# A change to a kernel

A Trainium2 kernel in raw Bass. Each change is traced through the code before it is run; then its result is given, and at the end why.

## The inputs

From the reference program:

~~~python
kernel_name = 'mk_decoder_preln_d1_seqx_r8_5c9738'
~~~

The reference program's inputs, by name, type and shape:

~~~text
x: float32 [4, 512, 128]
ctx_1024: float32 [4, 77, 128]
L0_attn_Wu: float32 [256, 128]
L0_attn_bu: float32 [256]
L0_attn_Wv: float32 [256, 128]
L0_attn_bv: float32 [256]
L0_attn_Wo: float32 [128, 256]
L0_attn_bo: float32 [128]
L0_attn_zero: float32 [8, 1]
L0_attn_pos: float32 [8, 255]
L0_xattn_Wq: float32 [128, 16, 64]
L0_xattn_Wk: float32 [128, 16, 64]
L0_xattn_Wv: float32 [128, 16, 64]
L0_xattn_Wo: float32 [16, 64, 128]
L0_xattn_proj: float32 [128, 64]
L0_ffn_router_w: float32 [8, 128]
L0_ffn_w_gate: float32 [8, 256, 128]
L0_ffn_w_up: float32 [8, 256, 128]
L0_ffn_w_down: float32 [8, 128, 256]
~~~

## The kernel

This version passes the check below. Parts that the changes do not touch are left out, as marked.

~~~python
import concourse.bass as bass
from concourse import mybir
from contextlib import ExitStack
F32 = mybir.dt.float32
F32R = mybir.dt.float32r
BF16 = mybir.dt.bfloat16
I32 = mybir.dt.int32
U32 = mybir.dt.uint32
ALU = mybir.AluOpType
ACT = mybir.ActivationFunctionType
AX = mybir.AxisListType
P = 128
NB = 4
POS = 512
TPB = POS // P
TILES = NB * TPB
# ... lines 17 to 19 left out
H, DH, M = 16, 64, 128
HA = P + 2
G = 4
NG = H // G
UNITS = H // 2
LAG = 3
E, HID = 8, 256
TOKENS = NB * POS
TOPK = 2
CAP = TOKENS
ROW = P + 2
PAD_ROW = E * CAP
BLOCKS = 40
RING = 8
EARLY = 2 * RING
LATE = BLOCKS - EARLY
# ... lines 36 to 39 left out
RATIO = float(M) ** -0.5
NO_DEST = TOPK * TOKENS
def decoder_kernel(nc, x, ctxT, wuv, bu, bv, woaT, bo, coef, wkv, wqo, projT, router, wgu, wd,
                   out, xs, ys):
    with ExitStack() as ctx:
# ... lines 45 to 48 left out
        X = sb("X", [P, TILES, P])
        y2T_hi = sb("y2T_hi", [P, NB, POS], F32R)
        y2T_lo = sb("y2T_lo", [P, NB, POS], F32R)
        feat_hi = sb("feat_hi", [P, H * M], F32R)
        feat_lo = sb("feat_lo", [P, H * M], F32R)
        kvw_hi = sb("kvw_hi", [P, NB, H * HA], F32R)
        kvw_lo = sb("kvw_lo", [P, NB, H * HA], F32R)
# ... lines 56 to 66 left out
        iota_e = sb("iota_e", [P, E])
        tri = sb("tri", [P, E, E])
        before = sb("before", [P, P], BF16)
        ones_bf = sb("ones_bf", [P, P], BF16)
        dest = sb("dest", [P, NB, TOPK, TPB], I32)
        seq = sb("seq", [1, LATE])
        pad_row = sb("pad_row", [P, ROW])
        base = sb("base", [P, E])
        table = sb("table", [1, BLOCKS], I32)
        word_of = sb("word_of", [1, BLOCKS // RING], I32)
        shifts = sb("shifts", [1, BLOCKS // RING, RING])
        with ExitStack() as first:
            def sa(name, shape, dt=F32):
                return sb(name, shape, dt, first)
# ... lines 81 to 88 left out
            wkv_sb = sa("wkv_sb", [P, H, P])
            wqo_sb = sa("wqo_sb", [P, H, P])
            wvo_hi = sa("wvo_hi", [P, H * P], F32R)
            wvo_lo = sa("wvo_lo", [P, H * P], F32R)
# ... lines 93 to 132 left out
        t_cnt = sb("t_cnt", [1, E], I32)
        t_nb = sb("t_nb", [1, E])
        t_prod = sb("t_prod", [1, E, E])
        t_end = sb("t_end", [1, E])
        t_start = sb("t_start", [1, E])
        t_val = sb("t_val", [1, E])
        t_ge = sb("t_ge", [1, 2, LATE, E])
        t_oh = sb("t_oh", [1, LATE, E])
        t_mul = sb("t_mul", [1, 2, LATE, E])
        t_sum = sb("t_sum", [1, 3, LATE])
        t_tmp = sb("t_tmp", [1, E])
        t_used = sb("t_used", [1, E])
# ... lines 145 to 154 left out
        xb = sb("xb", [P, RING, ROW])
        meta = sb("meta", [P, RING, 2], I32)
# ... lines 157 to 162 left out
        yo = sb("yo", [P, RING, P])
# ... lines 164 to 205 left out
        route = sem("route")
        dest_done, sent = sem("dest_done"), sem("sent")
        moe_hi_done, moe_split = sem("moe_hi_done"), sem("moe_split")
        table_step = sem("table_step")
        ld_xb = [sem(f"ld_xb{j}") for j in range(RING)]
# ... lines 211 to 214 left out
        y_sent = [sem(f"y_sent{j}") for j in range(RING)]
# ... lines 216 to 229 left out
        def batch(t, n):
            return t[:, n, :] if isinstance(n, int) else t[:, bass.ds(n, 1), :].rearrange("p a c -> p (a c)")
        def tile_of(n, t):
            return X[:, TPB * n + t, :] if isinstance(n, int) else \
                X[:, bass.ds(n * TPB + t, 1), :].rearrange("p a c -> p (a c)")
        xs_blocks = xs.rearrange("(a p) c -> p a c", p=P)
        x_view = x.rearrange("n (t p) d -> n p t d", p=P)
        out_view = out.rearrange("n (t p) d -> n p t d", p=P)
        ys_view = ys.rearrange("(k n t p) d -> k n p t d", k=TOPK, n=NB, p=P)
        FILL_ROWS = xs_blocks.shape[1]
        CONSTS = 16 + RING
        PE_MIXER, PE_OUT, PE_Y2, ACT_Y2, DVE_Y2, POOL_LN2 = 1, 2, 6, 6, 3, 2
        SPLIT = (3, 4, 6, 7, 9, 10, 12, 13)
        DVE_SPLIT = tuple(k - 2 for k in SPLIT)
        POOL_NORM = 3
        SCATTER = (13, 13, 14, 15)
        LATE_LO = (13, 14, 15)
        EARLY_LO = H - len(LATE_LO)
        DVE_NORM = 1
        DVE_ROUTE = (3, 4, 5, 5, 6, 6, 7, 7, 9, 9)
        ACT_Y3 = 6
        ACT_EXP = 8
        PE_Y3, PE_LOGITS, PE_RANKS = 6, 7, 12
        ROUTE_STEPS = 24
        TAKEN_STEP = 16
        FILLS = 3 * 16
        ROWS_EARLY, WORDS_EARLY, ROWS_LATE, WORDS_LATE = 21, 24, 50, 53
        LN1_STEPS = 10
        gu_bank, tx_bank, th_bank, dn_bank = bank[0:2], bank[2], bank[3:5], bank[5]
        def wait_past(eng, semaphore, value):
            if not isinstance(value, int) or value > 0:
                eng.wait_ge(semaphore, value)
        def wait_lo(eng, n, h):
            if h < 0:
                n, h = n - 1, h + H
            if isinstance(n, int) and n < 0:
                return
            if h in LATE_LO:
                eng.wait_ge(q_lo_late, n * len(LATE_LO) + LATE_LO.index(h) + 1)
            else:
# ... lines 270 to 277 stand in the diff
            if not isinstance(value, int):
                eng.sem_inc(waits_passed, 1)
        def pipeline(eng, stages, window=None, beside=None, late=None):
            depth = max(lag for lag, _ in stages)
            def tick(i, j):
                for lag, fn in stages:
                    s = i * RING + (j - lag)
                    if not isinstance(s, int) or 0 <= s < BLOCKS:
                        fn(s, (j - lag) % RING, i + (j - lag) // RING, *((j - lag,) if window else ()))
            for i in range(EARLY // RING):
                if window:
                    window(i)
                for j in range(RING):
                    tick(i, j)
                    for step in (beside or {}).get(i * RING + j, ()):
                        step()
            if late:
                late()
            with eng.Fori(EARLY // RING, BLOCKS // RING) as i:
                if window:
                    window(i)
                for j in range(RING):
                    tick(i, j)
            if window:
                window(BLOCKS // RING)
            for j in range(depth):
                tick(BLOCKS // RING, j)
        @block.sync
        def _(sp):
            sp.dma_start(projT_sb[:, :], projT).then_inc(ld_proj, 16)
            for g in range(NG):
                sp.dma_start(wkv_sb[:, G * g:G * (g + 1), :], wkv[:, G * g:G * (g + 1), :]).then_inc(ld_wkv[g], 16)
            sp.dma_start(ctxT_sb[:, :], ctxT).then_inc(ld_ctx, 16)
            sp.dma_start(wqo_sb[:, :, :], wqo).then_inc(ld_wqo, 16)
            sp.dma_start(wuv_sb, wuv).then_inc(ld_wuv, 16)
            for dst, src in ((bias_v[:, :], bv), (bias_u[:, :], bu), (bias_o[:, :], bo), (coef_sb[:, :, :], coef)):
# ... lines 314 to 317 left out
            for a in range(0, FILL_ROWS, 43):
                sp.dma_start(xs_blocks[:, a:a + 43, :],
                             pad_row[:, :].unsqueeze(1).broadcast_to([P, 43, ROW])).then_inc(filled, 16)
# ... lines 321 to 328 left out
            sp.wait_ge(table_step, ROWS_EARLY)
            sp.wait_ge(sent, 16 * TOPK * TPB * (NB - 1))
            sp.wait_ge(num_done, NB * H * TPB)
            def load_block(s, j, reused):
                row = sp.value_load(table[0:1, bass.ds(s, 1)], min_val=0, max_val=PAD_ROW)
                if reused:
                    sp.wait_ge(tx_full, s - RING + 1)
                    sp.wait_ge(meta_done, s - RING + 1)
                sp.dma_start(xb[:, j, :], xs[bass.ds(row, P), :]).then_inc(ld_xb[j], 16)
            for j in range(RING):
                load_block(j, j, False)
            for s in range(RING, EARLY):
                load_block(s, s % RING, True)
            sp.wait_ge(table_step, ROWS_LATE)
            sp.wait_ge(sent, 16 * TOPK * TPB * NB)
            with sp.Fori(EARLY // RING, BLOCKS // RING) as i:
                for j in range(RING):
                    load_block(i * RING + j, j, True)
            for j in range(RING):
                sp.wait_ge(y_sent[j], 16 * BLOCKS // RING)
# ... lines 349 to 352 left out
            for n in range(NB):
                sp.wait_ge(add_step, 2 * (n + 1))
                sp.dma_start(out_view[n, :, :, :], X[:, TPB * n:TPB * (n + 1), :]).then_inc(stored, 16)
            sp.wait_ge(stored, 16 * NB)
        @block.gpsimd
        def _(pool):
            g = nc.gpsimd
            made = []
            def const(ins):
                ins.then_inc(consts, 1)
                made.append(ins)
# ... lines 364 to 369 left out
            const(g.memset(tri[:, :, :], 1.0))
            const(g.memset(before[:, :], 1.0))
            const(g.memset(ones_bf[:, :], 1.0))
            const(g.iota(dest[:, :, :, :], [[POS, NB], [TOKENS, TOPK], [P, TPB]], base=0, channel_multiplier=1))
            const(g.iota(iota_e[:, :], [[1, E]], base=0, channel_multiplier=0, allow_small_or_imprecise_dtypes=True))
            pool.wait_ge(consts, 11)
            const(g.affine_select(out=ident[:, :], in_=ident[:, :], compare_op=ALU.not_equal, fill=1.0,
                                  base=0, pattern=[[-1, P]], channel_multiplier=1))
            const(g.memset(vw[:, :, :, P:P + 1], 1.0))
            const(g.iota(pad_row[:, P:P + 1].bitcast(I32), [[1, 1]], base=NO_DEST, channel_multiplier=0))
            const(g.affine_select(out=tri[:, :, :], in_=tri[:, :, :], compare_op=ALU.is_ge, fill=0.0,
                                  base=0, pattern=[[1, E], [-1, E]], channel_multiplier=0))
            const(g.affine_select(out=before[:, :], in_=before[:, :], compare_op=ALU.is_gt, fill=0.0,
                                  base=0, pattern=[[1, P]], channel_multiplier=-1))
            for j in range(RING):
                const(g.memset(shifts[:, :, j:j + 1], float(1 << EBITS * j)))
            assert len(made) == CONSTS
            g.iota(seq[:, :], [[P, LATE]], base=-PAD_ROW, channel_multiplier=0,
                   allow_small_or_imprecise_dtypes=True).then_inc(ln1_step, 1)
            g.iota(base[:, :], [[CAP, E]], base=0, channel_multiplier=0,
                   allow_small_or_imprecise_dtypes=True).then_inc(ln1_step, 1)
            def ln1_chain(tiles, before):
                mean, var = moments[:, tiles, 0], moments[:, tiles, 1]
                steps = [
                    lambda: g.tensor_scalar(ln1[:, V_EPS, tiles], var, LN_EPS, None, ALU.add),
                    lambda: g.tensor_tensor(ln1[:, STD, tiles], var, p_half[:, tiles], ALU.pow),
                    lambda: g.tensor_tensor(ln1[:, RSTD, tiles], ln1[:, V_EPS, tiles], p_mhalf[:, tiles], ALU.pow),
                    lambda: g.tensor_tensor(ln1[:, RMS, tiles], ln1[:, STD, tiles], ln1[:, RSTD, tiles], ALU.mult),
                    lambda: g.tensor_scalar(ln1[:, STD, tiles], ln1[:, RMS, tiles], RMS_EPS, None, ALU.add),
                    lambda: g.tensor_tensor(ln1[:, INV, tiles], ln1[:, STD, tiles], p_mone[:, tiles], ALU.pow),
                    lambda: g.tensor_tensor(ln1[:, SCALE, tiles], ln1[:, INV, tiles], ln1[:, RSTD, tiles], ALU.mult),
                    lambda: g.tensor_scalar(ln1[:, ONE_RSTD, tiles], ln1[:, RSTD, tiles], 1.0, None, ALU.add),
                    lambda: g.tensor_tensor(ln1[:, NEG_SHIFT, tiles], mean, ln1[:, RSTD, tiles], ALU.mult),
                    lambda: g.tensor_scalar(ln1[:, SHIFT, tiles], ln1[:, NEG_SHIFT, tiles], -1.0, None, ALU.mult),
                ]
                assert len(steps) == LN1_STEPS
                for i, step in enumerate(steps):
# ... lines 407 to 409 left out
            ln1_chain(slice(0, TPB), 2)
            pool.wait_ge(moments_done, TILES)
            ln1_chain(slice(TPB, TILES), LN1_STEPS + 2)
            def split(dst_hi, dst_lo, src, done, count):
                g.tensor_copy(dst_hi, src).then_inc(done, 1)
                pool.wait_ge(done, count + 1)
                g.tensor_tensor(dst_lo, src, dst_hi, ALU.subtract).then_inc(done, 1)
            pool.wait_ge(ld_woa, 16)
            split(woa_hi[:, :, :], woa_lo[:, :, :], woa_sb[:, :, :], woa_split, 0)
            def ln_rstd(var_ap, step_sem, count):
                g.tensor_scalar(var_eps[:, :], var_ap, LN_EPS, None, ALU.add).then_inc(step_sem, 1)
                pool.wait_ge(step_sem, count + 1)
# ... lines 422 to 425 left out
            for n in range(NB):
# ... lines 427 to 429 left out
                for t in range(TPB):
                    i = TPB * n + t
                    g.tensor_scalar(X[:, i, :], X[:, i, :], ln1[:, ONE_RSTD, i:i + 1], ln1[:, SHIFT, i:i + 1],
                                    ALU.mult, ALU.add).then_inc(shortcut_done, 1)
                if n + 1 < NB:
                    pool.wait_ge(t_full, t_job("xn", n) + 1)
                    for t in range(TPB * (n + 1), TPB * (n + 2)):
                        g.tensor_scalar(xn[:, t % TPB, :], X[:, t, :], moments[:, t, 0:1], ln1[:, SCALE, t:t + 1],
                                        ALU.subtract, ALU.mult).then_inc(xn_done, 1)
# ... lines 439 to 441 left out
                g.tensor_tensor(o_lo[:, :, :], acc[:, n % 2, :, :], o_hi[:, :, :], ALU.subtract).then_inc(o_lo_done, 1)
            pool.wait_ge(filled, FILLS)
            def third_norm(m):
                wait_alone(pool, ln3_moments, m * TPB + TPB)
                g.tensor_scalar(var_eps[:, :], moments_b[:, :, 1], LN_EPS, None, ALU.add).then_inc(ln3_step, 1)
                if not isinstance(m, int) or m > 0:
# ... lines 448 to 452 left out
            def batch4(t, m):
                return t[:, m:m + 1, :, :] if isinstance(m, int) else t[:, bass.ds(m, 1), :, :]
            def scatter(m, t):
                if t == 0:
                    pool.wait_ge(dest_done, m + 1)
                    pool.sem_inc(waits_passed, 1)
                    wait_alone(pool, y3_twice, m + 1)
                    wait_alone(pool, route, m * ROUTE_STEPS + ROUTE_STEPS + 1)
                for k in range(TOPK):
                    g.indirect_dma_start(
                        out=xs, out_offset=bass.IndirectOffsetOnAxis(ap=slot_i[:, t, k:k + 1], axis=0),
                        in_=rows[:, k, t, :], in_offset=None).then_inc(sent, 16)
            def attention(n, m):
                for k in range(H):
                    if m is None and k == POOL_LN2:
                        ln2(NB - 1)
                    if m is not None and k == POOL_NORM:
                        third_norm(m)
                    for t in range(TPB):
                        if m is not None and k == SCATTER[t]:
                            scatter(m, t)
                    if k not in LATE_LO:
                        f = n * H + k
                        pool.wait_ge(q_hi_done, f + 1)
                        wait_past(pool, num_done, (f - 3) * TPB)
                        g.tensor_tensor(q_lo[:, k % 4, :], q[:, k % 2, :], q_hi[:, k % 4, :], ALU.subtract).then_inc(q_lo_done, 1)
            def last_routing():
                third_norm(NB - 1)
            over_batches(pool, attention, last_routing)
            def take_meta(s, j, turn):
                wait_alone(pool, ld_xb[j], turn * 16 + 16)
                if not isinstance(s, int) or s >= RING:
                    wait_alone(pool, y_sent[j], turn * 16)
                g.tensor_copy(meta[:, j, :], xb[:, j, P:P + 2].bitcast(I32)).then_inc(meta_done, 1)
            def send(s, j, turn):
                wait_alone(pool, yo_done, s + 1)
                g.indirect_dma_start(
# ... lines 490 to 496 stand in the diff
            for n in range(NB):
                act.dma_start(X[:, TPB * n:TPB * (n + 1), :], x_view[n, :, :, :]).then_inc(ld_x[n], 16)
            a.preload_act_table(ACT.Silu)
            def copy(dst, src, **kw):
                return a.activation(dst, src, ACT.Copy, **kw)
            for g in range(NG):
                act.wait_ge(wk_full, g + 1)
                copy(feat_hi[:, POS * g:POS * (g + 1)], fold_bank[g], scale=RATIO).then_inc(wk_hi_done, 1)
            act.wait_ge(ld_ctx, 16)
            copy(ctxT_hi[:, :], ctxT_sb[:, :]).then_inc(ctx_hi_done, 1)
            for g in range(NG):
                act.wait_ge(wvo_full, g + 1)
                copy(wvo_hi[:, POS * g:POS * (g + 1)], fold_bank[g]).then_inc(wvo_hi_done, 1)
            act.wait_ge(ld_wuv, 16)
            copy(wuv_hi[:, :], wuv_sb).then_inc(wuv_hi_done, 1)
            act.wait_ge(ld_small, 16 * 5)
            act.wait_ge(consts, CONSTS)
            def y2T_high(n):
                act.wait_ge(t_full, t_job("y2", n) + 1)
                copy(y2T_hi[:, n, :], t_bank).then_inc(y2T_hi_done, 1)
            def mixer_output(n):
                act.wait_ge(o_full, n + 1)
                if n:
                    act.wait_ge(t_full, t_job("out", n - 1) + 1)
                a.activation(outT[:, :], o_bank, ACT.Identity, bias=bias_o[:, 0:1]).then_inc(outT_done, 1)
            def wq_high(g):
                act.wait_ge(wq_full, g + 1)
                copy(feat_hi[:, POS * g:POS * (g + 1)], uv_bank[g % 2], scale=RATIO).then_inc(wq_hi_done, 1)
            for n in range(NB):
                def values(i):
                    f = NG * n + i
                    act.wait_ge(vw_full, f + 1)
                    if f >= 2:
                        act.wait_ge(ks_full, 2 * (f - 1))
                    copy(vw[:, i % 2, :, 0:P], kv_bank[1][0:CTX, :].rearrange("p (h d) -> p h d", h=G)).then_inc(vw_done, 1)
# ... lines 532 to 582 left out
            def exponentials(m):
                act.wait_ge(route, m * ROUTE_STEPS + 3)
                a.activation(l_exp[:, :, :], l_sub[:, :, :], ACT.Exp).then_inc(exp_done, 1)
            def attention(n, m):
                for k in range(H):
                    f = n * H + k
# ... lines 589 to 591 left out
                    if k or m is not None:
                        q_high(f - 1, (k - 1) % H)
# ... lines 594 to 610 left out
            def last_routing():
                q_high(NB * H - 1, H - 1)
# ... lines 613 to 628 left out
            pipeline(act, [(0, x_high), (1, gate), (2, h_high), (3, weigh)], beside={
# ... lines 630 to 633 left out
        def _(dve):
            v = nc.vector
            def lo(dst, src, hi, scale=1.0, op=ALU.mult):
                return v.scalar_tensor_tensor(dst, src, scale, hi, op, ALU.subtract)
            def first_moments(n):
                dve.wait_ge(ld_x[n], 16)
                for t in range(TPB * n, TPB * (n + 1)):
                    v.bn_stats(stats[:, t, :], X[:, t, :]).then_inc(stats_done, 1)
# ... lines 642 to 644 left out
            def wk_low(g):
                dve.wait_ge(wk_hi_done, g + 1)
                part = slice(POS * g, POS * (g + 1))
                lo(feat_lo[:, part], fold_bank[g], feat_hi[:, part], RATIO).then_inc(wk_lo_done, 1)
            def wvo_low(g):
                dve.wait_ge(wvo_hi_done, g + 1)
                part = slice(POS * g, POS * (g + 1))
                lo(wvo_lo[:, part], fold_bank[g], wvo_hi[:, part]).then_inc(wvo_lo_done, 1)
# ... lines 653 to 669 left out
            for t in range(TPB):
                v.tensor_scalar(xn[:, t, :], X[:, t, :], moments[:, t, 0:1], ln1[:, SCALE, t:t + 1],
                                ALU.subtract, ALU.mult).then_inc(xn_done, 1)
            steps = [0]
            def conv(ins):
                steps[0] += 1
                ins.then_inc(conv_step, 1)
            def residual(n):
                dve.wait_ge(t_full, t_job("out", n) + 1)
                dve.wait_ge(shortcut_done, TPB * (n + 1))
                part = X[:, TPB * n:TPB * (n + 1), :].rearrange("p t c -> p (t c)")
                v.tensor_tensor(part, part, t_bank, ALU.add).then_inc(t_free, 1)
                dve.wait_ge(t_free, t_job("out", n) + 1)
                for t in range(TPB):
                    v.bn_stats(stats[:, t, :], X[:, TPB * n + t, :]).then_inc(ln2_stats, 1)
# ... lines 685 to 687 left out
            def second_norm(n):
                dve.wait_ge(ln2_step, 2 * (n + 1))
                for t in range(TPB):
                    v.tensor_scalar(y2[:, t, :], X[:, TPB * n + t, :], moments_b[:, t, 0:1], rstd[:, t:t + 1],
                                    ALU.subtract, ALU.mult).then_inc(y2_done, 1)
# ... lines 693 to 695 left out
            def wq_low(g):
                dve.wait_ge(wq_hi_done, g + 1)
                part = slice(POS * g, POS * (g + 1))
                lo(feat_lo[:, part], uv_bank[g % 2], feat_hi[:, part], RATIO).then_inc(wq_lo_done, 1)
            for n in range(NB):
                def keys(i):
# ... lines 702 to 705 left out
                    v.tensor_scalar(kp[:, i % 2, :], kv_bank[0][0:CTX, :], 0.0, RELU_EPS, ALU.max, ALU.add).then_inc(kp_done, 1)
                def kvw_low(u):
                    dve.wait_ge(ks_hi_done, UNITS * n + u + 1)
                    part = slice(2 * HA * u, 2 * HA * (u + 1))
                    lo(kvw_lo[:, n, part], ks_bank[u % 2][:, 0:2 * HA], kvw_hi[:, n, part]).then_inc(ks_free, 1)
                def convolve(m):
                    for j in range(2):
                        if m == n:
                            conv(v.tensor_scalar(acc[:, n % 2, j, :], v_hist[:, 0, j, :], coef_sb[:, j, m:m + 1], None, ALU.mult))
                        else:
                            dve.wait_ge(conv_step, steps[0] - 1)
                            conv(v.scalar_tensor_tensor(acc[:, n % 2, j, :], v_hist[:, n - m, j, :], coef_sb[:, j, m:m + 1],
                                                        acc[:, n % 2, j, :], ALU.mult, ALU.add))
# ... lines 719 to 722 left out
                if n >= 2:
                    dve.wait_ge(o_lo_done, n - 1)
                if n:
                    convolve(n)
                    residual(n - 1)
                if n >= 2:
                    convolve(n - 1)
                kvw_low(0)
                kvw_low(1)
                keys(2)
                if n >= 3:
                    convolve(n - 2)
                kvw_low(2)
                kvw_low(3)
                keys(3)
                if n:
                    second_norm(n - 1)
                kvw_low(4)
                kvw_low(5)
                dve.wait_ge(uv_evac, 4 * n + 4)
                convolve(0)
                kvw_low(6)
                kvw_low(7)
                if n == NB - 1:
                    wq_low(0)
                    wq_low(1)
                if n:
                    y2T_low(n - 1)
                dve.wait_ge(conv_step, steps[0])
                v.tensor_tensor(acc[:, n % 2, :, :], acc[:, n % 2, :, :], u_sb[:, :, :], ALU.mult).then_inc(o_prod, 1)
            wq_low(2)
            wq_low(3)
            v.memset(l_max[:, :], 0.0).then_inc(route, 1)
            def over(ap, dim, shape):
                return ap.unsqueeze(dim).broadcast_to(shape)
# ... lines 758 to 763 stand in the diff
                banks = num[:, 2 * (h % 2):2 * (h % 2) + 2, 0:2 * HA].rearrange("p b (t c) -> p b t c", t=2)
                v.reciprocal(rden[:, h % 2, :].rearrange("p (b t) -> p b t", t=2), banks[:, :, :, P]).then_inc(rden_done, 1)
                wait_past(dve, att_done, f * TPB)
                dve.wait_ge(rden_done, f + 1)
                for t in range(TPB):
                    v.scalar_tensor_tensor(tile_of(n, t), banks[:, t // 2, t % 2, 0:P], rden[:, h % 2, t:t + 1], tile_of(n, t),
                                           ALU.mult, ALU.add).then_inc(att_done, 1)
            def third_moments(m):
                wait_alone(dve, att_done, m * H * TPB + H * TPB)
                for t in range(TPB):
                    v.bn_stats(stats[:, t, :], tile_of(m, t)).then_inc(ln3_stats, 1)
                wait_alone(dve, ln3_stats, m * TPB + TPB)
                for t in range(TPB):
                    v.bn_aggr(moments_b[:, t, :], stats[:, t, :]).then_inc(ln3_moments, 1)
            def third_norm(m):
                dve.wait_ge(ln3_step, m * 2 + 2)
                for t in range(TPB):
                    v.tensor_scalar(rows[:, 0, t, 0:P], tile_of(m, t), moments_b[:, t, 0:1], rstd[:, t:t + 1],
                                    ALU.subtract, ALU.mult).then_inc(y3_done, 1)
            def routing(m):
                count = [0]
                def step(make, wait=True):
                    if wait:
                        wait_alone(dve, route, m * ROUTE_STEPS + count[0] + 1)
                    count[0] += 1
                    make().then_inc(route, 1)
                kk, ke, e3 = [P, TPB, TOPK], [P, TPB, TOPK, E], [P, TPB, E]
                def softmax_start():
                    dve.wait_ge(logits_full, m + 1)
                    step(lambda: v.tensor_reduce(l_max[:, :], logits, AX.X, ALU.max), False)
                    step(lambda: v.tensor_tensor(l_sub[:, :, :], logits, over(l_max[:, :], 2, e3), ALU.subtract))
                def softmax_sum():
                    dve.wait_ge(exp_done, m + 1)
                    step(lambda: v.tensor_reduce(l_sum[:, :], l_exp[:, :, :], AX.X, ALU.add), False)
                    step(lambda: v.reciprocal(l_sum[:, :], l_sum[:, :]))
                def softmax_end():
                    step(lambda: v.tensor_tensor(prob[:, :, :], l_exp[:, :, :], over(l_sum[:, :], 2, e3), ALU.mult))
# ... lines 801 to 806 left out
                def choose():
                    step(lambda: v.tensor_copy(top_f[:, :, :], top_i[:, :, 0:TOPK]))
                    step(lambda: v.tensor_tensor(chosen[:, :, :, :], over(top_f[:, :, :], 3, ke),
                                                 iota_e[:, :].unsqueeze(1).unsqueeze(1).broadcast_to(ke), ALU.is_equal))
                def take():
                    step(lambda: v.tensor_tensor(taken[:, :, :], chosen[:, :, 0, :], chosen[:, :, 1, :], ALU.add))
                    step(lambda: v.tensor_tensor(w_sum[:, :], top_v[:, :, 0], top_v[:, :, 1], ALU.add), False)
                def weights():
                    step(lambda: v.reciprocal(w_sum[:, :], w_sum[:, :]))
                    step(lambda: v.tensor_tensor(rows[:, :, :, P + 1].rearrange("p k t -> p t k"), top_v[:, :, 0:TOPK],
                                                 over(w_sum[:, :], 2, kk), ALU.mult))
                def slots():
                    dve.wait_ge(rank_full, m + 1)
                    step(lambda: v.tensor_tensor(slot_e[:, :, :], rank, over(base[:, :], 1, e3), ALU.add), False)
                    step(lambda: v.tensor_tensor(slot_k[:, :, :, :], chosen[:, :, :, :], over(slot_e[:, :, :], 2, ke), ALU.mult))
                def places():
                    step(lambda: v.tensor_reduce(slot_f[:, :, :], slot_k[:, :, :, :], AX.X, ALU.add))
                    step(lambda: v.tensor_tensor(base[:, :], base[:, :], total, ALU.add), False)
                    step(lambda: v.tensor_copy(slot_i[:, :, :], slot_f[:, :, :]))
                    assert count[0] == ROUTE_STEPS, count[0]
                return [softmax_start, softmax_sum, softmax_end, top, top_index, choose, take, weights, slots, places]
            def attention(n, m):
                if m is not None:
                    third_moments(m)
                    steps = list(zip(DVE_ROUTE, routing(m), strict=True))
                for k in range(H):
                    if k + 2 in LATE_LO:
                        low_part(n, k + 2)
                    if m is None and k == 0:
                        residual(NB - 1)
                    weighted_sum(n, k)
                    if m is None and k == 0:
                        second_norm(NB - 1)
                    if m is None and k == DVE_Y2:
                        y2T_low(NB - 1)
                    if m is None and k in DVE_SPLIT:
                        e = DVE_SPLIT.index(k)
                        dve.wait_ge(moe_hi_done, 2 * e + 2)
                        v.tensor_tensor(wgu_lo[:, e, :], wgu_raw[:, e % 2, :], wgu_hi[:, e, :], ALU.subtract).then_inc(moe_split, 1)
                        v.tensor_tensor(wd_lo[:, e, :], wd_raw[:, e % 2, :], wd_hi[:, e, :], ALU.subtract).then_inc(moe_split, 1)
                    if m is not None:
                        if k == DVE_NORM:
                            third_norm(m)
# ... lines 850 to 855 stand in the diff
                wait_past(dve, num_done, (f - 3) * TPB)
                v.tensor_tensor(q_lo[:, h % 4, :], q[:, h % 2, :], q_hi[:, h % 4, :], ALU.subtract).then_inc(q_lo_late, 1)
# ... lines 858 to 915 stand in the diff
            def hidden(s, j, turn):
                dve.wait_ge(silu_done, s + 1)
                v.tensor_tensor(hid[:, j % 2, :], gu_bank[j % 2][:, HID:2 * HID], silu_g[:, j % 2, :], ALU.mult).then_inc(hid_done, 1)
            def h_low(s, j, turn):
                dve.wait_ge(hT_hi_done, s + 1)
                lo(hT_lo[:, j % 2, :], th_bank[j % 2][:, 0:HID], hT_hi[:, j % 2, :]).then_inc(hT_lo_done, 1)
# ... lines 922 to 928 stand in the diff
                for k in range(TOPK):
                    v.tensor_tensor(part, part, y_back[:, k, n, :], ALU.add).then_inc(add_step, 1)
                    if k == 0:
                        dve.wait_ge(add_step, 2 * n + 1)
        @block.tensor
        def _(pe):
            def transposes(dst, srcs):
                for i, src in enumerate(srcs):
                    last = nc.tensor.transpose(dst[:, P * i:P * (i + 1)], src, ident[:, :])
                return last
            pe.wait_ge(ld_proj, 16)
            def project(ps, w, g):
                for h in range(G * g, G * (g + 1)):
                    last = nc.tensor.matmul(ps[:, M * (h % G):M * (h % G + 1)], w[0:DH, h, :], projT_sb[:, :],
                                            start=True, stop=True)
                return last
            for g in range(NG):
                pe.wait_ge(ld_wkv[g], 16)
                project(fold_bank[g], wkv_sb, g).then_inc(wk_full, 1)
            pe.wait_ge(ld_wqo, 16)
            for g in range(NG):
                pe.wait_ge(wk_lo_done, g + 1)
                for h in range(G * g, G * (g + 1)):
                    last = nc.tensor.matmul(fold_bank[g][:, P * (h % G):P * (h % G + 1)], wkv_sb[DH:P, h, :],
                                            wqo_sb[DH:P, h, :], start=True, stop=True)
                last.then_inc(wvo_full, 1)
            def turn(kind, n):
                if t_job(kind, n):
                    pe.wait_ge(t_free, t_job(kind, n))
            def out_back(n):
                pe.wait_ge(outT_done, n + 1)
                turn("out", n)
                transposes(t_bank, [outT[:, P * t:P * (t + 1)] for t in range(TPB)]).then_inc(t_full, 1)
            def mixer_out(n):
                pe.wait_ge(o_lo_done, n + 1)
# ... lines 964 to 975 left out
            for n in range(NB):
                c_hi, c_lo = (c[:, CTX * n:CTX * (n + 1)] for c in (ctxT_hi, ctxT_lo))
                def context(i):
                    f = NG * n + i
                    part = slice(POS * i, POS * (i + 1))
# ... lines 981 to 984 left out
                    split_matmul(kv_bank[0][0:CTX, :], c_hi, c_lo, feat_hi[:, part], feat_lo[:, part]).then_inc(kp_full, 1)
# ... lines 986 to 989 left out
                    split_matmul(kv_bank[1][0:CTX, :], c_hi, c_lo, wvo_hi[:, part], wvo_lo[:, part]).then_inc(vw_full, 1)
# ... lines 991 to 1013 left out
                for i in range(4):
                    if 4 * n + i >= 2:
                        pe.wait_ge(uv_evac, 4 * n + i - 1)
                    w = slice(P * ((i + 2) % 4), P * ((i + 2) % 4 + 1))
# ... lines 1018 to 1041 left out
            def features(n, h):
                wait_past(pe, relu_done, n * H + h - 1)
                part = slice(M * h, M * (h + 1))
                split_matmul(z_bank[h % 2], feat_hi[:, part], feat_lo[:, part], batch(y2T_hi, n), batch(y2T_lo, n)
                             ).then_inc(z_full, 1)
            def numerators(n, h):
                f = n * H + h
                wait_lo(pe, n, h)
                kh, kl = (batch(k[:, :, HA * h:HA * (h + 1)], n) for k in (kvw_hi, kvw_lo))
                for t in range(TPB):
                    part = slice(P * t, P * (t + 1))
                    if t % 2 == 0:
                        wait_past(pe, att_done, (f - 2) * TPB + t + 2)
                    split_matmul(num[:, 2 * (h % 2) + t // 2, HA * (t % 2):HA * (t % 2 + 1)], q_hi[:, h % 4, part], q_lo[:, h % 4, part], kh, kl).then_inc(num_done, 1)
# ... lines 1056 to 1058 left out
            def router_logits(m):
                pe.wait_ge(y3T_done, m + 1)
                pe.wait_ge(route, m * ROUTE_STEPS + 1)
# ... lines 1062 to 1065 left out
            def ranks(m):
                pe.wait_ge(route, m * ROUTE_STEPS + TAKEN_STEP + 1)
                nc.tensor.matmul(o_bank[:, 64:64 + TPB * E], before[:, :], taken[:, :, :].rearrange("p t e -> p (t e)"),
                                 start=True, stop=False, skip_group_check=True)
                for t in range(TPB):
                    if t + 1 < TPB:
                        nc.tensor.matmul(o_bank[:, 64 + E * (t + 1):64 + E * TPB].rearrange("p (a e) -> p a e", e=E), ones_bf[:, :],
                                         taken[:, t, :].unsqueeze(1).broadcast_to([P, TPB - 1 - t, E]),
# ... lines 1074 to 1077 left out
            def attention(n, m):
                for k in range(H):
# ... lines 1080 to 1082 left out
                    elif m is not None:
                        numerators(m, k - LAG + H)
                    if m is None:
# ... lines 1086 to 1091 left out
                        if k == H - 1:
# ... lines 1093 to 1100 left out
            def last_routing():
                for h in range(H - LAG, H):
                    numerators(NB - 1, h)
            over_batches(pe, attention, last_routing)
            pe.wait_ge(table_step, WORDS_EARLY)
            pe.wait_ge(att_done, NB * H * TPB)
# ... lines 1107 to 1111 left out
            def gate_up(s, j, turn, offset):
                e = expert(offset)
                pe.wait_ge(xT_lo_done, s + 1)
                if not isinstance(s, int) or s >= 2:
# ... lines 1116 to 1118 left out
            def turn_h(s, j, turn, offset):
                pe.wait_ge(hid_done, s + 1)
                if not isinstance(s, int) or s >= 2:
                    pe.wait_ge(hT_lo_done, s - 1)
                transposes(th_bank[j % 2], [hid[:, j % 2, P * c:P * (c + 1)] for c in range(2)]).then_inc(th_full, 1)
            def down(s, j, turn, offset):
# ... lines 1125 to 1127 left out
                for c in range(2):
                    part = slice(P * c, P * (c + 1))
                    last = split_matmul(dn_bank[:, 0:P], hT_hi[:, j % 2, part], hT_lo[:, j % 2, part],
                                        wd_hi[:, bass.ds(e, 1), part].rearrange("p a c -> p (a c)"),
                                        wd_lo[:, bass.ds(e, 1), part].rearrange("p a c -> p (a c)"),
                                        start=c == 0, stop=c == 1)
                last.then_inc(dn_full, 1)
            words = []
            def load_experts(i):
                words[:] = [pe.value_load(word_of[0:1, bass.ds(w, 1)]) if not isinstance(w, int) or 0 <= w < BLOCKS // RING
                            else None for w in (i - 1, i)]
            def expert(offset):
                word = words[0] if offset < 0 else words[1]
                return ((word >> (EBITS * (offset % RING))) & (E - 1)).with_bounds(min_val=0, max_val=E - 1)
            def batch_r(t, e):
                return t[:, bass.ds(e, 1), :].rearrange("p a c -> p (a c)")
            pipeline(pe, [(0, turn_x), (1, gate_up), (2, turn_h), (3, down)], load_experts, beside={
                2: [lambda: turn_rows(NB - 1)], 3: [lambda: router_logits(NB - 1)], 10: [lambda: ranks(NB - 1)]},
                late=lambda: pe.wait_ge(table_step, WORDS_LATE))
def kernel(**inputs):
# ... lines 1148 to 1170 left out
    for name, a in arrays.items():
        feed["in_" + name] = np.ascontiguousarray(a)
        args.append(nc.dram_tensor("in_" + name, a.shape, F32, kind="ExternalInput").ap())
    out = nc.dram_tensor("out", (NB, POS, P), F32, kind="ExternalOutput").ap()
    dispatched = nc.dram_tensor("dispatched", (PAD_ROW + P, ROW), F32, kind="Internal").ap()
# ... lines 1176 to 1179 left out
~~~

## The check

Each version is built for the chip and then run in the instruction-level simulator with its race detector on. The run must end, and the outputs must be finite and agree with the reference within bounds. A version can fail by a data race, a semaphore race, a deadlock, NaN or inf, wrong values, a read of memory that it has not written, or a refusal by the build. The simulator fills memory that was never written with NaN and refuses most reads of bytes that still belong to an earlier tile. The race detector takes semaphore waits and drains, with what follows from them, as order. Queue order serves between TensorE's matmuls and transposes, except in the row-tile case below; on another engine it does not order a compute instruction's write after an earlier compute instruction's read, whatever the distance. It also counts as data races, when nothing orders them, two engines on one PSUM bank and 32-partition quadrant, reads included; two matmuls from different row tiles of one tiling mode into one bank and quadrant; and two Pool instructions in which different Q7 cores both read or both write the same 16 partitions, the cores being counted from each operand's start partition. A wait on an engine's compute instruction covers its earlier compute instructions. Most reads of SBUF or PSUM bytes last written under another tensor's name are refused, padding included.

## Change 1, to the kernel above

~~~diff
--- before.py
+++ after.py
@@ -270,8 +270,9 @@
                 eng.wait_ge(q_lo_done, n * EARLY_LO + h + 1)
         def over_batches(eng, body, end):
             body(0, None)
-            with eng.Fori(1, NB) as n:
+            with eng.Fori(1, NB - 1) as n:
                 body(n, n - 1)
+            body(NB - 1, NB - 2)
             end()
         def wait_alone(eng, semaphore, value):
             eng.wait_ge(semaphore, value)
@@ -490,7 +491,7 @@
                     out=ys, out_offset=bass.IndirectOffsetOnAxis(ap=meta[:, j, 0:1], axis=0),
                     in_=yo[:, j, :], in_offset=None, bounds_check=NO_DEST - 1, oob_is_err=False).then_inc(y_sent[j], 16)
             pipeline(pool, [(0, take_meta), (3, send)],
-                     beside={12 + t: [lambda t=t: scatter(NB - 1, t)] for t in range(TPB)})
+                     beside={12: [lambda t=t: scatter(NB - 1, t) for t in range(TPB)]})
         @block.scalar
         def _(act):
             a = nc.scalar
@@ -758,6 +759,61 @@
             logits = o_bank[:, 0:TPB * E].rearrange("p (t e) -> p t e", e=E)
             rank = o_bank[:, 64:64 + TPB * E].rearrange("p (t e) -> p t e", e=E)
             total = o_bank[:, 128:128 + E]
+            tcount = [0]
+            def table_steps(first, count, start, stop):
+                for make, wait in blocks_table(first, count)[start:stop]:
+                    if wait and tcount[0]:
+                        dve.wait_ge(table_step, tcount[0])
+                    tcount[0] += 1
+                    make().then_inc(table_step, 1)
+            o = slice(0, 1)
+            def blocks_table(first, count):
+                steps = []
+                def tstep(make, wait=True):
+                    steps.append((make, wait))
+                early = first == 0
+                sh = [1, count, E]
+                ge, oh, mul = t_ge[o, :, 0:count, :], t_oh[o, 0:count, :], t_mul[o, :, 0:count, :]
+                tstep(lambda: v.scalar_tensor_tensor(t_val[o, :], iota_e[o, :], -float(CAP), base[o, :], ALU.mult, ALU.add))
+                tstep(lambda: v.tensor_scalar(t_cnt[o, :], t_val[o, :], 0.0 if early else float(P - 1), None, ALU.add))
+                tstep(lambda: v.tensor_scalar(t_cnt[o, :], t_cnt[o, :], 7, None, ALU.arith_shift_right))
+                tstep(lambda: v.tensor_copy(t_nb[o, :], t_cnt[o, :]))
+                if not early:
+                    tstep(lambda: v.tensor_tensor(t_nb[o, :], t_nb[o, :], t_used[o, :], ALU.subtract))
+                tstep(lambda: v.tensor_tensor(t_prod[o, :, :], tri[o, :, :], t_nb[o, :].unsqueeze(1).broadcast_to([1, E, E]), ALU.mult))
+                tstep(lambda: v.tensor_reduce(t_end[o, :], t_prod[o, :, :], AX.X, ALU.add))
+                tstep(lambda: v.tensor_tensor(t_start[o, :], t_end[o, :], t_nb[o, :], ALU.subtract))
+                if not early:
+                    tstep(lambda: v.tensor_tensor(t_tmp[o, :], t_start[o, :], t_used[o, :], ALU.subtract))
+                from_start = t_start if early else t_tmp
+                tstep(lambda: v.tensor_scalar(t_val[o, :], from_start[o, :], -float(P), None, ALU.mult))
+                tstep(lambda: v.scalar_tensor_tensor(t_val[o, :], iota_e[o, :], float(CAP), t_val[o, :], ALU.mult, ALU.add))
+                tstep(lambda: v.tensor_scalar(t_sum[o, 0, 0:E], t_start[o, :], float(P), -float(PAD_ROW), ALU.mult, ALU.add), False)
+                tstep(lambda: v.tensor_scalar(t_sum[o, 1, 0:E], t_end[o, :], float(P), -float(PAD_ROW), ALU.mult, ALU.add), False)
+                for i in range(2):
+                    tstep(lambda: v.tensor_tensor(ge[:, i, :, :], seq[o, 0:count].unsqueeze(2).broadcast_to(sh),
+                                                  t_sum[o, i, 0:E].unsqueeze(1).broadcast_to(sh), ALU.is_ge), i == 0)
+                tstep(lambda: v.tensor_tensor(oh, ge[:, 0, :, :], ge[:, 1, :, :], ALU.subtract))
+                tstep(lambda: v.tensor_tensor(mul[:, 0, :, :], oh, t_val[o, :].unsqueeze(1).broadcast_to(sh), ALU.mult))
+                tstep(lambda: v.tensor_tensor(mul[:, 1, :, :], oh, iota_e[o, :].unsqueeze(1).broadcast_to(sh), ALU.mult), False)
+                tstep(lambda: v.tensor_reduce(t_sum[o, 0, 0:count], oh, AX.X, ALU.add), False)
+                tstep(lambda: v.tensor_reduce(t_sum[o, 1:3, 0:count], mul, AX.X, ALU.add))
+                tstep(lambda: v.tensor_tensor(t_sum[o, 0, 0:count], t_sum[o, 0, 0:count], seq[o, 0:count], ALU.mult), False)
+                tstep(lambda: v.tensor_tensor(t_sum[o, 1, 0:count], t_sum[o, 1, 0:count], t_sum[o, 0, 0:count], ALU.add))
+                tstep(lambda: v.tensor_scalar(table[o, first:first + count], t_sum[o, 1, 0:count], float(PAD_ROW), None, ALU.add))
+                assert len(steps) == (ROWS_EARLY if early else ROWS_LATE - WORDS_EARLY - 3)
+                words = slice(first // RING, (first + count) // RING)
+                tstep(lambda: v.tensor_tensor(t_sum[o, 2, 0:count], t_sum[o, 2, 0:count],
+                                              shifts[o, 0:count // RING, :].rearrange("p a b -> p (a b)"), ALU.mult), False)
+                tstep(lambda: v.tensor_reduce(t_sum[o, 0, 0:count // RING],
+                                              t_sum[o, 2, 0:count].rearrange("p (a b) -> p a b", b=RING), AX.X, ALU.add))
+                tstep(lambda: v.tensor_copy(word_of[o, words], t_sum[o, 0, 0:count // RING]))
+                assert len(steps) == (WORDS_EARLY if early else WORDS_LATE - WORDS_EARLY - 3)
+                if early:
+                    tstep(lambda: v.tensor_scalar(t_tmp[o, :], t_end[o, :], float(EARLY), None, ALU.min))
+                    tstep(lambda: v.tensor_scalar(t_nb[o, :], t_start[o, :], float(EARLY), None, ALU.min), False)
+                    tstep(lambda: v.tensor_tensor(t_used[o, :], t_tmp[o, :], t_nb[o, :], ALU.subtract))
+                return steps
             def weighted_sum(n, h):
                 f = n * H + h
                 dve.wait_ge(num_done, f * TPB + TPB)
@@ -850,6 +906,9 @@
                         for at, step in steps:
                             if at == k:
                                 step()
+                        if isinstance(n, int) and k >= H - 6:
+                            i = 5 * (k - (H - 6))
+                            table_steps(0, EARLY, i, i + 5)
             def low_part(n, h):
                 f = n * H + h
                 dve.wait_ge(q_hi_done, f + 1)
@@ -858,58 +917,6 @@
             def last_routing():
                 third_moments(NB - 1)
             over_batches(dve, attention, last_routing)
-            tcount = [0]
-            def tstep(make, wait=True):
-                if wait and tcount[0]:
-                    dve.wait_ge(table_step, tcount[0])
-                tcount[0] += 1
-                make().then_inc(table_step, 1)
-            o = slice(0, 1)
-            def blocks_table(first, count):
-                early = first == 0
-                sh = [1, count, E]
-                ge, oh, mul = t_ge[o, :, 0:count, :], t_oh[o, 0:count, :], t_mul[o, :, 0:count, :]
-                tstep(lambda: v.scalar_tensor_tensor(t_val[o, :], iota_e[o, :], -float(CAP), base[o, :], ALU.mult, ALU.add))
-                tstep(lambda: v.tensor_scalar(t_cnt[o, :], t_val[o, :], 0.0 if early else float(P - 1), None, ALU.add))
-                tstep(lambda: v.tensor_scalar(t_cnt[o, :], t_cnt[o, :], 7, None, ALU.arith_shift_right))
-                tstep(lambda: v.tensor_copy(t_nb[o, :], t_cnt[o, :]))
-                if not early:
-                    tstep(lambda: v.tensor_tensor(t_nb[o, :], t_nb[o, :], t_used[o, :], ALU.subtract))
-                tstep(lambda: v.tensor_tensor(t_prod[o, :, :], tri[o, :, :], t_nb[o, :].unsqueeze(1).broadcast_to([1, E, E]), ALU.mult))
-                tstep(lambda: v.tensor_reduce(t_end[o, :], t_prod[o, :, :], AX.X, ALU.add))
-                tstep(lambda: v.tensor_tensor(t_start[o, :], t_end[o, :], t_nb[o, :], ALU.subtract))
-                if not early:
-                    tstep(lambda: v.tensor_tensor(t_tmp[o, :], t_start[o, :], t_used[o, :], ALU.subtract))
-                from_start = t_start if early else t_tmp
-                tstep(lambda: v.tensor_scalar(t_val[o, :], from_start[o, :], -float(P), None, ALU.mult))
-                tstep(lambda: v.scalar_tensor_tensor(t_val[o, :], iota_e[o, :], float(CAP), t_val[o, :], ALU.mult, ALU.add))
-                tstep(lambda: v.tensor_scalar(t_sum[o, 0, 0:E], t_start[o, :], float(P), -float(PAD_ROW), ALU.mult, ALU.add), False)
-                tstep(lambda: v.tensor_scalar(t_sum[o, 1, 0:E], t_end[o, :], float(P), -float(PAD_ROW), ALU.mult, ALU.add), False)
-                for i in range(2):
-                    tstep(lambda: v.tensor_tensor(ge[:, i, :, :], seq[o, 0:count].unsqueeze(2).broadcast_to(sh),
-                                                  t_sum[o, i, 0:E].unsqueeze(1).broadcast_to(sh), ALU.is_ge), i == 0)
-                tstep(lambda: v.tensor_tensor(oh, ge[:, 0, :, :], ge[:, 1, :, :], ALU.subtract))
-                tstep(lambda: v.tensor_tensor(mul[:, 0, :, :], oh, t_val[o, :].unsqueeze(1).broadcast_to(sh), ALU.mult))
-                tstep(lambda: v.tensor_tensor(mul[:, 1, :, :], oh, iota_e[o, :].unsqueeze(1).broadcast_to(sh), ALU.mult), False)
-                tstep(lambda: v.tensor_reduce(t_sum[o, 0, 0:count], oh, AX.X, ALU.add), False)
-                tstep(lambda: v.tensor_reduce(t_sum[o, 1:3, 0:count], mul, AX.X, ALU.add))
-                tstep(lambda: v.tensor_tensor(t_sum[o, 0, 0:count], t_sum[o, 0, 0:count], seq[o, 0:count], ALU.mult), False)
-                tstep(lambda: v.tensor_tensor(t_sum[o, 1, 0:count], t_sum[o, 1, 0:count], t_sum[o, 0, 0:count], ALU.add))
-                tstep(lambda: v.tensor_scalar(table[o, first:first + count], t_sum[o, 1, 0:count], float(PAD_ROW), None, ALU.add))
-                assert tcount[0] == (ROWS_EARLY if early else ROWS_LATE), tcount
-                words = slice(first // RING, (first + count) // RING)
-                tstep(lambda: v.tensor_tensor(t_sum[o, 2, 0:count], t_sum[o, 2, 0:count],
-                                              shifts[o, 0:count // RING, :].rearrange("p a b -> p (a b)"), ALU.mult), False)
-                tstep(lambda: v.tensor_reduce(t_sum[o, 0, 0:count // RING],
-                                              t_sum[o, 2, 0:count].rearrange("p (a b) -> p a b", b=RING), AX.X, ALU.add))
-                tstep(lambda: v.tensor_copy(word_of[o, words], t_sum[o, 0, 0:count // RING]))
-                assert tcount[0] == (WORDS_EARLY if early else WORDS_LATE), tcount
-                if early:
-                    tstep(lambda: v.tensor_scalar(t_tmp[o, :], t_end[o, :], float(EARLY), None, ALU.min))
-                    tstep(lambda: v.tensor_scalar(t_nb[o, :], t_start[o, :], float(EARLY), None, ALU.min), False)
-                    tstep(lambda: v.tensor_tensor(t_used[o, :], t_tmp[o, :], t_nb[o, :], ALU.subtract))
-            dve.wait_ge(route, (NB - 1) * ROUTE_STEPS + 1)
-            blocks_table(0, EARLY)
             def x_low(s, j, turn):
                 dve.wait_ge(xT_hi_done, s + 1)
                 lo(xT_lo[:, j % 2, :], tx_bank[:, 0:P], xT_hi[:, j % 2, :]).then_inc(xT_lo_done, 1)
@@ -922,7 +929,8 @@
             part = routing(NB - 1)
             pipeline(dve, [(0, x_low), (1, hidden), (2, h_low)], beside={
                 1: [lambda: third_norm(NB - 1)], 4: part[0:1], 6: part[1:2], 7: part[2:4], 8: part[4:6], 9: part[6:8],
-                11: part[8:10], 12: [lambda: dve.wait_ge(route, NB * ROUTE_STEPS + 1), lambda: blocks_table(EARLY, LATE)]})
+                11: part[8:10],
+                **{12 + i: [lambda i=i: table_steps(EARLY, LATE, 8 * i, 8 * i + 8)] for i in range(4)}})
             for n in range(NB):
                 dve.wait_ge(ld_y[n], 16 * TOPK)
                 part = X[:, TPB * n:TPB * (n + 1), :].rearrange("p t c -> p (t c)")
~~~

### Trace

1. Hunks in order.
- `over_batches`: the loop becomes `Fori(1, NB - 1)`, plus a static `body(NB - 1, NB - 2)`, on every engine that uses it.
- Pool `beside`: four `scatter(NB - 1, t)` calls move from ticks 12..15 to tick 12 (`slot_i`, `rows`, `sent`).
- DVE: `tcount`, `table_steps` and `blocks_table` move ahead of the attention code. `tstep` now appends `(make, wait)` to a list instead of issuing. Buffers are the `t_*` tiles, `table`, `word_of` and semaphore `table_step`.
- DVE `attention`: five early table steps per head for k = 10..15.
- The old block goes, with `dve.wait_ge(route, (NB - 1) * ROUTE_STEPS + 1)`.
- DVE pipeline: the late table is spread over ticks 12..15, and `dve.wait_ge(route, NB * ROUTE_STEPS + 1)` goes.

2. Loop peel, NB = 4. The trips are body(0, None), the loop with n = 1 and 2, then body(3, 2). Together these are the same (n, m) pairs as before. Do integer arguments break a helper? `batch`, `tile_of`, `wait_past` and `batch4` all branch on `isinstance`. `wait_lo(pe, 2, h)` gives n * 3 + index + 1 or n * 13 + h + 1, the same numbers the register form gives. `wait_alone` with an integer skips `eng.sem_inc(waits_passed, 1)`. No printed line waits on `waits_passed`; its definition is left out. Nothing printed breaks.

3. Pool scatters. At tick 12, t = 0 waits for `dest_done` 4, `y3_twice` 4 and `route` >= 3 * 24 + 25 = 97. Does Pool at tick 12 block something that DVE needs for 97? DVE issues `part[8:10]` at tick 11, and its tick 11 needs blocks up to 11, whose `take_meta` precedes Pool's scatters. The wait already stood at tick 12 for t = 0. The other three calls carry no waits, so no cycle appears. SP's wait `sent` >= 16 * 2 * 4 * 4 = 512 is still reached.

4. Counts of the early table. Rows: `t_val`, two `t_cnt`, `t_nb`, `t_prod`, `t_end`, `t_start` (7), two `t_val` (9), two `t_sum` (11), two `ge` (13), `oh`, two `mul` (16), two reduces (18), `t_sum` mult, `t_sum` add, `table` (21). This matches `ROWS_EARLY`. Three word steps give 24, and three `t_used` steps give 27. Slices 0:5 to 25:30 over k = 10..15 cover all 27. The late list has 23, then 26 steps: 50 - 24 - 3 = 23 and 53 - 24 - 3 = 26. Slices of 8 over four ticks cover 26, and `tcount` ends at 53. The asserts hold, and the milestones 21, 24, 50 and 53 fall where the waiters expect them.

5. Does the early table run only once? The guard is `isinstance(n, int) and k >= H - 6`, inside `if m is not None`. n = 0 has m None, and the loop n is a register, so only n = 3 enters.

6. `base` without the removed waits. `places` runs at k = 9 with m = 2. Step index 22 is `base += total`, and index 23 (`slot_i`) first waits for route >= 2 * 24 + 23 + 1 = 72. That value needs the increment of index 22, since the memset gave 1 and 48 + 23 steps follow. The base add is therefore finished before table step 0 reads it at k = 10. For the late table, index 23 of routing(3) waits for 96, which covers the add again. In the other direction, table step 1 waits for `table_step` >= 1, so the early read of `base` ends before routing(3) writes it. The removed waits are covered by the one before `slot_i`.

7. Deferred execution. Before, `tstep` called `make()` at once, inside the loop. Now `blocks_table` builds the whole list, returns, and `table_steps` calls `make()` afterwards. Which lambdas read a name that changes between? `ge`, `oh`, `mul`, `sh`, `words`, `from_start` and `first` are fixed for a given call. The pair under `for i in range(2)` is different: `tstep(lambda: v.tensor_tensor(ge[:, i, :, :], ..., t_sum[o, i, 0:E]..., ALU.is_ge), i == 0)`. The flag `i == 0` is evaluated at append time, giving True then False. The body's `i` is looked up when called, after the loop has ended, and is 1 for both. The `i` in `attention` and the default `i=i` in the pipeline dictionary belong to other scopes and do not help.

8. Following this at n = 3. The early indices 11 and 12 are the `ge` pair, and slice 10:15 at k = 12 holds both. Index 11 waits for `table_step` >= 11, then writes `t_ge[0, 1, 0:16, :]` from `t_sum[0, 1]`. Index 12 has wait False and writes the same bytes, `t_ge[0, 1, 0:16, :]`, immediately after. No semaphore wait or drain stands between these two VectorE writes. The passing code had disjoint planes 0 and 1 there, which is why the wait could be omitted. The VectorE page of the Trainium skill describes the DRAIN as a start-to-start gap and not a data-visibility fence, and the check takes only waits and drains as order on this engine. Two unordered writes to the same bytes result.

9. The next consequence is index 13, `oh = ge[:, 0] - ge[:, 1]`, which waits for 13. Plane 0 of `t_ge` has no writer anywhere in the printed code, so this reads never-written SBUF, filled with NaN. Plane 1 holds the comparison against the end only. That is a second certain fault, one instruction later, and it would poison `table` and the row addresses.

10. Other deferred captures. `part` and the dictionary's `lambda i=i` bind correctly, and so does `lambda t=t` in Pool's list. For wait=False steps at slice boundaries, early index 10 starts a slice and writes `t_sum[0, 1]`, disjoint from index 9. Its source `t_end` was finished before index 9, through earlier waits. That place is sound.

11. Weighing. The peel, the counts, the scatters and the removed waits close. The late-bound `i` does not. It makes the two comparison steps write one plane back to back with no wait, and leaves the other plane unwritten. Both faults occur on every schedule. The overlapping writes come first in time, and the unwritten read needs both to have completed. The forecast is a data race on `t_ge`, with the read of unwritten memory as the close alternative if same-engine write-after-write is tolerated.

Verdict before the run: it fails with a data race (chance of passing: 2 in 100).

### Result

The version read memory that it had not written, or went out of bounds.

~~~text
RuntimeError: Attempt to read data for sbuf tensor t_ge (id: 91) accessed memory that's potentially conflicting with
  - kp (line 46, 
~~~

## Trying a fix

Steps 7 to 9 of the trace found this fault. The message's `t_ge` is plane 0, read by `oh`; its bytes were last written as `kp`. Both lambdas see `i` equal to 1, and `lambda i=i` supplies planes 0 and 1. The message is cut after line 46.

~~~diff
--- before.py
+++ after.py
@@ -792,5 +792,5 @@
                 tstep(lambda: v.tensor_scalar(t_sum[o, 1, 0:E], t_end[o, :], float(P), -float(PAD_ROW), ALU.mult, ALU.add), False)
                 for i in range(2):
-                    tstep(lambda: v.tensor_tensor(ge[:, i, :, :], seq[o, 0:count].unsqueeze(2).broadcast_to(sh),
+                    tstep(lambda i=i: v.tensor_tensor(ge[:, i, :, :], seq[o, 0:count].unsqueeze(2).broadcast_to(sh),
                                                   t_sum[o, i, 0:E].unsqueeze(1).broadcast_to(sh), ALU.is_ge), i == 0)
                 tstep(lambda: v.tensor_tensor(oh, ge[:, 0, :, :], ge[:, 1, :, :], ALU.subtract))
~~~

The two comparisons now write planes 0 and 1 from their own `t_sum` rows, so the missing wait between them is sound and `oh` reads written bytes, in both tables. No count or space changes. The remaining risk is a hidden second fault: the early table runs before the last heads finish, and its `t_*` tiles reuse earlier bytes such as those of `kp`. Left-out declarations decide whether a tile still used in attention shares them. That is the main doubt. Chance of passing: 82 in 100.

The patched version passed the check.

The run confirms that binding `i` at append time cures the fault. No hidden fault showed up: the peel, the moved scatters, the spread tables and the dropped waits passed together, though none was tested alone. The doubt about `t_*` tiles sharing bytes with tiles still in use was a guess at left-out declarations; the check found no such conflict. The patch gives up no part of the change and adds no wait; it was not run on a chip.

## Why change 1 failed

The rule that decides the case comes from the check: most reads of bytes last written under another tensor's name are refused, and this read by `oh` was. Before the change the same lambda was safe, because the old `tstep` called `make()` inside the loop, while `i` still had the value of its own pass.

A chip would be harmed too, by the code's logic (not run): the start comparison never executes, so `oh`, `table` and `word_of` are built from leftover bytes.

The trace in hindsight. Steps 7 and 9 reach the cause; the error is in step 11, which ranks a race first on the strength of step 8. Step 8 says "the check takes only waits and drains as order on this engine" and concludes that indices 11 and 12 race. The printed check takes waits and drains, with what follows from them, as order, and lets queue order serve between TensorE's matmuls and transposes; that covers a write after a write on VectorE too, so step 8 stands. The run reported no race on the pair and stopped at the refused read; that does not make the pair ordered. The patched version does not have the pair: its two writes go to planes 0 and 1.

Step 9 held a failure that the check names too, and it is the one that the run reported. It also calls plane 0 "never-written SBUF, filled with NaN". The printed code opens `with ExitStack() as first` for early tiles and creates `t_ge` afterwards, which made leftover bytes of another tensor a real possibility. The message shows that refusal, not NaN.

To carry over. When a change turns immediate calls into a list of lambdas run later, check each loop variable the lambdas read; if it is bound late, find which slice then has no writer before its first read. Where the trace finds both a race and a read that the check refuses, name both as possible results: the run may report either.
